# A change to a kernel

A Trainium2 kernel in Tile for eight cores. Each change is traced through the code before it is run; then its result is given, and at the end why.

## The reference

~~~python
import numpy as np
import jax
import jax.numpy as jnp
def _softmax(x, axis=-1):
    return jax.nn.softmax(x, axis=axis)
def _gelu(x):
    return jax.nn.gelu(x, approximate=True)
def _silu(x):
    return jax.nn.silu(x)
def _sigmoid(x):
    return jax.nn.sigmoid(x)
def _layernorm(x, axis=-1, eps=1e-05):
    m = jnp.mean(x, axis=axis, keepdims=True)
    v = jnp.var(x, axis=axis, keepdims=True)
    return (x - m) / jnp.sqrt(v + eps)
def _scatter_add(tgt, idx, src, axis=0):
    return tgt.at[idx].add(src)
def _segment_sum(src, seg, n):
    return jax.ops.segment_sum(src, seg, n)
kernel_name = 'mk_adj_preln_d1_adj_r2_d2340b'
def setup_float32(seed: int=0):
    np.random.seed(seed)
    _w = jnp.asarray
    def _rec_inputs():
        import jax
        import jax.numpy as jnp
        _gk = jax.random.key(0)
        x = -0.0005207 + 1.001 * jax.random.normal(jax.random.fold_in(_gk, 1), (8192, 128), jnp.float32)
        _a = jax.random.bernoulli(jax.random.fold_in(_gk, 2), 0.000244141, (8192, 8192))
        _a = jnp.logical_or(_a, jnp.swapaxes(_a, -1, -2))
        _a = jnp.logical_or(_a, jnp.eye(8192, dtype=bool))
        _af = _a.astype(jnp.float32)
        _af = _af * jax.random.uniform(jax.random.fold_in(_gk, 3), (8192, 8192), jnp.float32, 0.05, 1)
        adj = _af
        return (x, adj)
    x, adj = _rec_inputs()
    def _L0_gnn_setup():
        import jax, jax.numpy as jnp
        import numpy as np
        N = 4096
        D_IN = 128
        D_OUT = 128
        key = jax.random.key(0)
        k1, k2, k3 = jax.random.split(key, 3)
        x = jax.random.normal(k1, (N, D_IN), dtype=jnp.float32)
        adj = jax.random.uniform(k2, (N, N), dtype=jnp.float32)
        W = jax.random.normal(k3, (D_OUT, D_IN), dtype=jnp.float32) * (1.0 / np.sqrt(D_IN))
        return {'x': x, 'adj': adj, 'W': W}
    _L0_gnn_all = _L0_gnn_setup()
    _L0_gnn_in = {k: v for k, v in _L0_gnn_all.items() if k in ('W',)}
    del _L0_gnn_all
    return {'x': x, 'adj': adj, 'L0_gnn_W': _L0_gnn_in['W']}
def reference_float32(x, adj, L0_gnn_W):
    import jax
    import jax.numpy as jnp
    def _L0_gnn_ref(x, adj, W):
        import jax, jax.numpy as jnp
        import numpy as np
        N = 4096
        D_IN = 128
        D_OUT = 128
        A_hat = adj + jnp.eye(adj.shape[0], dtype=adj.dtype)
        d_inv_sqrt = jnp.sum(A_hat, axis=1) ** (-0.5)
        A_norm = d_inv_sqrt[:, None] * A_hat * d_inv_sqrt[None, :]
        support = x @ W.T
        out = A_norm @ support
        return jax.nn.relu(out)
    h = jnp.maximum(_layernorm(x, axis=-1), 0.0)
    x = x + _L0_gnn_ref(h, adj, L0_gnn_W)
    return x
_drawn_inputs = setup_float32
def setup_float32(seed=0):
    import zlib
    import numpy as np
    out = dict(_drawn_inputs(seed))
    spreads = {}
    factors = {}
    for name, (base, spread) in spreads.items():
        noise = np.random.default_rng([zlib.crc32(name.encode()), seed]).standard_normal(out[name].shape)
        drawn = base * np.exp(spread * noise) if base else spread * noise
        out[name] = jnp.asarray(drawn.astype(out[name].dtype))
    for name, factor in factors.items():
        out[name] = (out[name] * factor).astype(out[name].dtype)
    return out
def setup_inputs():
    return {k: jnp.asarray(v).astype(jnp.bfloat16) for k, v in setup_float32(0).items()}
def reference(**inputs):
    out = reference_float32(**{k: v.astype(jnp.float32) for k, v in inputs.items()})
    return jax.tree.map(lambda v: v.astype(jnp.bfloat16), out)
~~~

## The kernel

This version passes the check below.

~~~python
import concourse.bass as bass
from concourse import mybir
from concourse.masks import make_identity
F32 = mybir.dt.float32
BF = mybir.dt.bfloat16
U32 = mybir.dt.uint32
ACTF = mybir.ActivationFunctionType
ALU = mybir.AluOpType
ENG = mybir.EngineType
N = 8192
D = 128
R = 8
ROWS = N // R
NT = ROWS // 32
CA = 1600
EPS = 1e-5
UNITS = [2] * 15 + [1, 1]
LAG = 2
def input_shard_spec():
    s = ("core_a", "core_b", "hbm")
    return {"x": (s, None), "adj": (s, None)}
def kernel(tc, ins, outs):
    nc = tc.nc
    x, adj, w = ins["x"], ins["adj"], ins["L0_gnn_W"]
    out = outs[0]
    ne = len(UNITS)
    starts = [sum(UNITS[:e]) for e in range(ne)]
    unit_of = [e for e in range(ne) for _ in range(UNITS[e])]
    with (
        tc.sbuf_pool(name="big", bufs=1) as big,
        tc.psum_pool(name="ps", bufs=1) as ps,
        tc.psum_pool(name="ps2", bufs=2) as ps2,
    ):
        at = big.tile([128, NT, ROWS], U32, name="at")
        h_all = big.tile([128, NT, 2, D], BF, name="h_all")
        xin = big.tile([128, 8, 2048], BF, name="xin")
        gath = xin[:, 0:4, :].rearrange("p t x -> p (t x)").rearrange("p (r f z) -> p r f z", r=R, f=2)
        d_in = [big.tile([128, UNITS[e], 2], F32, name=f"d_in{e}") for e in range(ne)]
        d_out = [big.tile([16, UNITS[e], 2], F32, name=f"d_out{e}") for e in range(ne)]
        d_sq = [big.tile([16, UNITS[e], 2], F32, name=f"d_sq{e}") for e in range(ne)]
        ident = big.tile([128, 128], F32, name="ident")
        identb = big.tile([128, 128], BF, name="identb")
        sel = big.tile([128, 32], F32, name="sel")
        zero = big.tile([128, 512], BF, name="zero")
        xs = big.tile([128, 16, D], BF, name="xs")
        hs = big.tile([128, 16, D], BF, name="hs")
        st = big.tile([128, 16, 6], F32, name="st")
        mv = big.tile([128, 16, 2], F32, name="mv")
        rs = big.tile([128, 16], F32, name="rs")
        nb = big.tile([128, 16], F32, name="nb")
        wsb = big.tile([128, D], BF, name="wsb")
        wt = big.tile([128, D], BF, name="wt")
        pa = big.tile([128, NT], F32, name="pa")
        pd = big.tile([128, NT], F32, name="pd")
        junk_a = big.tile([128, CA], BF, name="junk_a")
        junk_d = big.tile([128, (2048 - CA) // 2], BF, name="junk_d")
        d32 = big.tile([32, 32], F32, name="d32")
        d_nat = big.tile([128, 2, 4], F32, name="d_nat")
        dh_nat = big.tile([128, 8, D], BF, name="dh_nat")
        oT = big.tile([128, ROWS], BF, name="oT")
        yv = big.tile([128, 2, 512], F32, name="yv")
        o_sb = big.tile([128, 2, 512], BF, name="o_sb")
        acc = [ps.tile([128, 512], F32, name=f"acc{k}") for k in range(2)]
        with (
            tc.collective(
                replica_groups=[list(range(R))],
                shared_outs=[h_all[:], gath] + [t[:] for t in d_in],
                sems=ne + 3,
            ) as cc,
            tc.manual_schedule(),
        ):
            make_identity(nc, ident[:])
            xp = x.rearrange("(g c a e) d -> g a c (e d)", g=8, c=4, a=16)
            for g in range(8):
                nc.gpsimd.dma_start(
                    xs[16 * g : 16 * g + 16, 0:8, :].rearrange("a (c e) d -> a c (e d)", e=2), xp[g]
                )
            for f in range(2):
                nc.scalar.dma_start(
                    xs[:, 8 + 4 * f : 12 + 4 * f, :],
                    x[512 * f : 512 * f + 512].rearrange("(p u) d -> p u d", u=4),
                )
            nc.scalar.dma_start(wsb[:], w[:, :])
            nc.vector.memset(zero[:], 0.0)
            x_units = {}
            def load(u):
                xt = xin[:, 2 * (u % 4) : 2 * (u % 4) + 2, :]
                for q in range(4):
                    nc.sync.dma_start(
                        xt[32 * q : 32 * q + 32],
                        adj[64 * u : 64 * u + 64, 2048 * q : 2048 * q + 2048].rearrange(
                            "(t b) x -> b t x", b=32
                        ),
                    )
                x_units[u] = xt
            def group(t):
                xt = x_units[t // 2]
                v = xt[:, t % 2, :]
                nc.vector.transpose(
                    out=at[:, :, 32 * t : 32 * t + 32],
                    in_=v.bitcast(U32).rearrange("p (s c a) -> p c s a", s=2, a=16),
                )
                n = (2048 - CA) // 2
                nc.scalar.activation(
                    out=junk_a[:], in_=v[:, 0:CA], func=ACTF.Copy, accum_out=pa[:, t : t + 1]
                )
                nc.vector.scalar_tensor_tensor(
                    out=junk_d[:],
                    in0=v[:, CA : CA + n],
                    scalar=1.0,
                    in1=v[:, CA + n : 2048],
                    op0=ALU.mult,
                    op1=ALU.add,
                    accum_out=pd[:, t : t + 1],
                )
            def layernorm(lo):
                for k in range(lo, lo + 8):
                    nc.vector.bn_stats(out=st[:, k, :], in_=xs[:, k, :])
                for k in range(lo, lo + 8):
                    nc.vector.bn_aggr(out=mv[:, k, :], in_=st[:, k, :])
                s = slice(lo, lo + 8)
                nc.vector.tensor_scalar(
                    out=rs[:, s], in0=mv[:, s, 1], scalar1=EPS, scalar2=None, op0=ALU.add
                )
                nc.scalar.activation(out=rs[:, s], in_=rs[:, s], func=ACTF.Sqrt)
                nc.vector.reciprocal(out=rs[:, s], in_=rs[:, s])
                nc.vector.scalar_tensor_tensor(
                    out=nb[:, s], in0=mv[:, s, 0], scalar=-1.0, in1=rs[:, s], op0=ALU.mult, op1=ALU.mult
                )
                for k in range(lo, lo + 8):
                    nc.gpsimd.tensor_scalar(
                        out=hs[:, k, :],
                        in0=xs[:, k, :],
                        scalar1=rs[:, k : k + 1],
                        scalar2=nb[:, k : k + 1],
                        op0=ALU.mult,
                        op1=ALU.add,
                    )
                nc.vector.tensor_scalar(
                    out=hs[:, s, :], in0=hs[:, s, :], scalar1=0.0, scalar2=None, op0=ALU.max
                )
            rowsum_ps = {}
            def combine(e):
                p = ps2.tile([16, UNITS[e], 2], F32, name="comb")
                s = slice(starts[e], starts[e] + UNITS[e])
                for par in range(2):
                    for k, part in enumerate((pa, pd)):
                        nc.tensor.matmul(
                            p[:, :, par], lhsT=sel[:, par::2], rhs=part[:, s], start=k == 0, stop=k == 1
                        )
                rowsum_ps[e] = p
            def invsqrt(e):
                nc.scalar.activation(out=d_sq[e][:], in_=rowsum_ps[e][:], func=ACTF.Sqrt, bias=1.0)
                nc.vector.reciprocal(out=d_out[e][:], in_=d_sq[e][:])
            def send_d(e):
                inc = cc.remote_dma_broadcast_einops(
                    d_in[e][:].rearrange("p t e -> p (t e)"),
                    d_out[e][:].rearrange("p t e -> p (t e)"),
                    remote_sem=cc.sems[e],
                    repeat="R a f -> S (R a) f",
                )
                cc.wait_inc(cc.sems[e], inc, acquire=[d_in[e][:]])
            def scale(e):
                s, n = starts[e], UNITS[e]
                if e >= ne - 2:
                    for k in range(n):
                        for par in range(2):
                            hv = h_all[:, s + k, par, :]
                            nc.vector.tensor_scalar(
                                out=hv, in0=hv, scalar1=d_in[e][:, k, par : par + 1], scalar2=None, op0=ALU.mult
                            )
                else:
                    hv = h_all[:, s : s + n].rearrange("p t e d -> p (t e) d")
                    dv = d_in[e][:].rearrange("p t e -> p (t e)").unsqueeze(2)
                    nc.gpsimd.tensor_tensor(
                        out=hv, in0=hv, in1=dv.to_broadcast([128, 2 * n, D]), op=ALU.mult
                    )
            atb = at[:].rearrange("p c i -> p (c i)").bitcast(BF).rearrange("p (c i e) -> p c e i", c=NT, e=2)
            def mm(c, par, i0, i1, stop=False):
                while i0 < i1:
                    bank = i0 // 512
                    hi = min(i1, 512 * bank + 512)
                    nc.tensor.matmul(
                        acc[bank][:, i0 - 512 * bank : hi - 512 * bank],
                        lhsT=h_all[:, c, par, :],
                        rhs=atb[:, c, par, i0:hi],
                        start=False,
                        stop=stop,
                        skip_group_check=True,
                    )
                    i0 = hi
            done = [[False] * ne for _ in range(ne)]
            def main(je, ie, i_bank=None, stop=False):
                blocks = [b for b in range(ie + 1) if not done[je][b]]
                if not blocks:
                    return
                runs = []
                for b in blocks:
                    lo, hi = 32 * starts[b], 32 * (starts[b] + UNITS[b])
                    if runs and runs[-1][1] == lo:
                        runs[-1][1] = hi
                    else:
                        runs.append([lo, hi])
                    done[je][b] = True
                for k in range(UNITS[je]):
                    for par in range(2):
                        for lo, hi in runs:
                            mm(starts[je] + k, par, lo, hi)
            for u in range(4):
                load(u)
            nc.gpsimd.tensor_copy(identb[:], ident[:])
            nc.gpsimd.tensor_add(sel[:], ident[:, 0:32], ident[:, 32:64])
            nc.gpsimd.tensor_add(sel[:], sel[:], ident[:, 64:96])
            nc.gpsimd.tensor_add(sel[:], sel[:], ident[:, 96:128])
            wps = ps2.tile([128, D], BF, name="wps")
            nc.tensor.transpose(wps[:], wsb[:], identb[:])
            for k in range(2):
                nc.tensor.matmul(acc[k][:], lhsT=zero[:, 0:128], rhs=zero[:], start=True, stop=False, skip_group_check=True)
            pending = None
            for t in range(NT):
                e = unit_of[t]
                group(t)
                if t % 2 == 1 and t // 2 + 4 < NT // 2:
                    load(t // 2 + 4)
                if t == 0:
                    nc.vector.tensor_copy(wt[:], wps[:])
                if t == 1:
                    layernorm(0)
                    inc = cc.remote_dma_broadcast_einops(
                        h_all[:].rearrange("p c e d -> p (c e d)"),
                        hs[:, 0:8, :].rearrange("p k d -> p (k d)"),
                        remote_sem=cc.sems[ne],
                        repeat="R (g a) f -> S (R a) (g f)",
                        sizes={"g": 8, "a": 16},
                    )
                    cc.wait_inc(cc.sems[ne], inc, acquire=[h_all[:]])
                if t == 8:
                    layernorm(8)
                if pending is not None:
                    invsqrt(pending)
                    send_d(pending)
                    if pending - 1 >= 0:
                        scale(pending - 1)
                    pending = None
                if t == starts[e] + UNITS[e] - 1:
                    combine(e)
                    last = e == ne - 1
                    if last:
                        invsqrt(e)
                        send_d(e)
                    else:
                        pending = e
                    if e >= LAG:
                        main(e - LAG, e)
                        if e % 2 == 1 or last:
                            for je in range(e - LAG):
                                main(je, e)
            dps = ps2.tile([32, 32], F32, name="comb")
            nc.tensor.matmul(dps[:], lhsT=pa[:], rhs=sel[:], start=True, stop=False)
            nc.tensor.matmul(dps[:], lhsT=pd[:], rhs=sel[:], start=False, stop=True)
            nc.scalar.activation(out=d32[:], in_=dps[:], func=ACTF.Sqrt, bias=1.0)
            nc.vector.reciprocal(out=d32[:], in_=d32[:])
            for f in range(2):
                nc.scalar.dma_start(
                    d_nat[:, f, :], d32[16 * f : 16 * f + 16, :]
                )
            scale(ne - 2)
            main(ne - 2, ne - 1)
            nc.gpsimd.tensor_tensor(
                out=dh_nat[:],
                in0=hs[:, 8:16, :],
                in1=d_nat[:].rearrange("p f u -> p (f u)").unsqueeze(2).to_broadcast([128, 8, D]),
                op=ALU.mult,
            )
            for f in range(2):
                for u in range(4):
                    nc.tensor.matmul(
                        acc[f][:, u::4],
                        lhsT=dh_nat[:, 4 * f + u, :],
                        rhs=identb[:],
                        start=False,
                        stop=False,
                        skip_group_check=True,
                    )
            scale(ne - 1)
            for f in range(2):
                k0 = starts[ne - 1]
                for k in range(UNITS[ne - 1]):
                    for par in range(2):
                        mm(k0 + k, par, 512 * f, 512 * f + 512, stop=(k == UNITS[ne - 1] - 1 and par == 1))
                if f == 0:
                    nc.scalar.copy(out=oT[:, 0:512], in_=acc[0][:])
                else:
                    nc.vector.tensor_copy(oT[:, 512:1024], acc[1][:])
            for f in range(2):
                y = ps.tile([128, 4, D], F32, name=f"y{f}")
                for u in range(4):
                    nc.tensor.matmul(
                        y[:, u, :], lhsT=oT[:, 512 * f + u : 512 * f + 512 : 4], rhs=wt[:], start=u == 0, stop=u == 3,
                        skip_group_check=True,
                    )
                yf = yv[:, f, :].rearrange("p (u d) -> p u d", u=4)
                nc.vector.tensor_tensor(
                    out=yf, in0=y[:], in1=d_nat[:, f, :].unsqueeze(2).to_broadcast([128, 4, D]), op=ALU.mult
                )
                nc.vector.scalar_tensor_tensor(
                    out=o_sb[:, f, :],
                    in0=yv[:, f, :],
                    scalar=0.0,
                    in1=xs[:, 8 + 4 * f : 12 + 4 * f, :].rearrange("p u d -> p (u d)"),
                    op0=ALU.max,
                    op1=ALU.add,
                )
                inc = cc.remote_dma_broadcast_einops(
                    gath[:, :, f, :],
                    o_sb[:, f, :],
                    remote_sem=cc.sems[ne + 1 + f],
                    repeat="R p f -> S p R f",
                )
                cc.wait_inc(cc.sems[ne + 1 + f], inc, acquire=[gath[:, :, f, :]])
            for f in range(2):
                nc.sync.dma_start(
                    out.rearrange("(r f p u) d -> f p r (u d)", r=R, f=2, u=4)[f], gath[:, :, f, :]
                )
~~~

## The check

Each version is built for the chip and then run in the instruction-level simulator with its race detector on. The run must end, and the outputs must be finite and agree with the reference within bounds. A version can fail by a data race, a semaphore race, a deadlock, NaN or inf, wrong values, a read of memory that it has not written, or a refusal by the build. The simulator fills memory that was never written with NaN and refuses most reads of bytes that still belong to an earlier tile. Tile gives a tile its slot at its first write; tiles of one tag take their slots in the order in which the code first writes them, while other ready work may be reordered; a deadlock over slots is found when the kernel is built.

## Change 1, to the kernel above

~~~diff
--- before.py
+++ after.py
@@ -12,9 +12,9 @@
 R = 8
 ROWS = N // R
 NT = ROWS // 32
-CA = 1600
+CA = 1664
 EPS = 1e-5
-UNITS = [2] * 15 + [1, 1]
+UNITS = [4, 4] + [2] * 11 + [1, 1]
 LAG = 2
 def input_shard_spec():
     s = ("core_a", "core_b", "hbm")
@@ -33,8 +33,8 @@
     ):
         at = big.tile([128, NT, ROWS], U32, name="at")
         h_all = big.tile([128, NT, 2, D], BF, name="h_all")
-        xin = big.tile([128, 8, 2048], BF, name="xin")
-        gath = xin[:, 0:4, :].rearrange("p t x -> p (t x)").rearrange("p (r f z) -> p r f z", r=R, f=2)
+        xin = [big.tile([128, 4, 2048], BF, name=f"xin{k}") for k in range(2)]
+        gath = xin[1][:].rearrange("p t x -> p (t x)").rearrange("p (r f z) -> p r f z", r=R, f=2)
         d_in = [big.tile([128, UNITS[e], 2], F32, name=f"d_in{e}") for e in range(ne)]
         d_out = [big.tile([16, UNITS[e], 2], F32, name=f"d_out{e}") for e in range(ne)]
         d_sq = [big.tile([16, UNITS[e], 2], F32, name=f"d_sq{e}") for e in range(ne)]
@@ -42,24 +42,27 @@
         identb = big.tile([128, 128], BF, name="identb")
         sel = big.tile([128, 32], F32, name="sel")
         zero = big.tile([128, 512], BF, name="zero")
-        xs = big.tile([128, 16, D], BF, name="xs")
-        hs = big.tile([128, 16, D], BF, name="hs")
-        st = big.tile([128, 16, 6], F32, name="st")
-        mv = big.tile([128, 16, 2], F32, name="mv")
-        rs = big.tile([128, 16], F32, name="rs")
-        nb = big.tile([128, 16], F32, name="nb")
+        xp = big.tile([128, 8, D], BF, name="xp")
+        xn = big.tile([128, 2, 4 * D], BF, name="xn")
+        hs = big.tile([128, 8, D], BF, name="hs")
+        st = big.tile([128, 8, 6], F32, name="st")
+        mv = big.tile([128, 8, 2], F32, name="mv")
+        rs = big.tile([128, 8], F32, name="rs")
+        nb = big.tile([128, 8], F32, name="nb")
+        hT = big.tile([128, ROWS], BF, name="hT")
+        hw = big.tile([128, 8, D], BF, name="hw")
         wsb = big.tile([128, D], BF, name="wsb")
         wt = big.tile([128, D], BF, name="wt")
         pa = big.tile([128, NT], F32, name="pa")
         pd = big.tile([128, NT], F32, name="pd")
         junk_a = big.tile([128, CA], BF, name="junk_a")
-        junk_d = big.tile([128, (2048 - CA) // 2], BF, name="junk_d")
-        d32 = big.tile([32, 32], F32, name="d32")
+        junk_d = big.tile([128, 1024], BF, name="junk_d")
+        d32 = big.tile([16, 2, 32], F32, name="d32")
         d_nat = big.tile([128, 2, 4], F32, name="d_nat")
-        dh_nat = big.tile([128, 8, D], BF, name="dh_nat")
         oT = big.tile([128, ROWS], BF, name="oT")
         yv = big.tile([128, 2, 512], F32, name="yv")
         o_sb = big.tile([128, 2, 512], BF, name="o_sb")
+        y = [ps.tile([128, 4, D], F32, name=f"y{k}") for k in range(2)]
         acc = [ps.tile([128, 512], F32, name=f"acc{k}") for k in range(2)]
         with (
             tc.collective(
@@ -70,75 +73,70 @@
             tc.manual_schedule(),
         ):
             make_identity(nc, ident[:])
-            xp = x.rearrange("(g c a e) d -> g a c (e d)", g=8, c=4, a=16)
-            for g in range(8):
-                nc.gpsimd.dma_start(
-                    xs[16 * g : 16 * g + 16, 0:8, :].rearrange("a (c e) d -> a c (e d)", e=2), xp[g]
-                )
-            for f in range(2):
-                nc.scalar.dma_start(
-                    xs[:, 8 + 4 * f : 12 + 4 * f, :],
-                    x[512 * f : 512 * f + 512].rearrange("(p u) d -> p u d", u=4),
-                )
+            xv = x.rearrange("(g c a e) d -> c g a (e d)", g=8, c=4, a=16)
+            for c in range(4):
+                nc.scalar.dma_start(xp[:, 2 * c : 2 * c + 2, :].rearrange("p e d -> p (e d)"), xv[c])
             nc.scalar.dma_start(wsb[:], w[:, :])
             nc.vector.memset(zero[:], 0.0)
-            x_units = {}
-            def load(u):
-                xt = xin[:, 2 * (u % 4) : 2 * (u % 4) + 2, :]
+            def slots(t, n):
+                if t >= NT - 2:
+                    return xin[0][:, t - NT + 2 : t - NT + 2 + n, :]
+                return xin[(t // 4) % 2][:, t % 4 : t % 4 + n, :]
+            def slot(t):
+                return slots(t, 1)[:, 0, :]
+            def load(t0, n):
+                xt = slots(t0, n)
                 for q in range(4):
                     nc.sync.dma_start(
                         xt[32 * q : 32 * q + 32],
-                        adj[64 * u : 64 * u + 64, 2048 * q : 2048 * q + 2048].rearrange(
+                        adj[32 * t0 : 32 * t0 + 32 * n, 2048 * q : 2048 * q + 2048].rearrange(
                             "(t b) x -> b t x", b=32
                         ),
                     )
-                x_units[u] = xt
-            def group(t):
-                xt = x_units[t // 2]
-                v = xt[:, t % 2, :]
-                nc.vector.transpose(
-                    out=at[:, :, 32 * t : 32 * t + 32],
-                    in_=v.bitcast(U32).rearrange("p (s c a) -> p c s a", s=2, a=16),
-                )
-                n = (2048 - CA) // 2
+            def sums(t, ca):
+                v = slot(t)
+                n = (2048 - ca) // 2
                 nc.scalar.activation(
-                    out=junk_a[:], in_=v[:, 0:CA], func=ACTF.Copy, accum_out=pa[:, t : t + 1]
+                    out=junk_a[:, 0:ca], in_=v[:, 0:ca], func=ACTF.Copy, accum_out=pa[:, t : t + 1]
                 )
                 nc.vector.scalar_tensor_tensor(
-                    out=junk_d[:],
-                    in0=v[:, CA : CA + n],
+                    out=junk_d[:, 0:n],
+                    in0=v[:, ca : ca + n],
                     scalar=1.0,
-                    in1=v[:, CA + n : 2048],
+                    in1=v[:, ca + n : 2048],
                     op0=ALU.mult,
                     op1=ALU.add,
                     accum_out=pd[:, t : t + 1],
                 )
-            def layernorm(lo):
-                for k in range(lo, lo + 8):
-                    nc.vector.bn_stats(out=st[:, k, :], in_=xs[:, k, :])
-                for k in range(lo, lo + 8):
+            def flip(t):
+                nc.vector.transpose(
+                    out=at[:, :, 32 * t : 32 * t + 32],
+                    in_=slot(t).bitcast(U32).rearrange("p (s c a) -> p c s a", s=2, a=16),
+                )
+            def layernorm():
+                for k in range(8):
+                    nc.vector.bn_stats(out=st[:, k, :], in_=xp[:, k, :])
+                for k in range(8):
                     nc.vector.bn_aggr(out=mv[:, k, :], in_=st[:, k, :])
-                s = slice(lo, lo + 8)
                 nc.vector.tensor_scalar(
-                    out=rs[:, s], in0=mv[:, s, 1], scalar1=EPS, scalar2=None, op0=ALU.add
-                )
-                nc.scalar.activation(out=rs[:, s], in_=rs[:, s], func=ACTF.Sqrt)
-                nc.vector.reciprocal(out=rs[:, s], in_=rs[:, s])
+                    out=rs[:], in0=mv[:, :, 1], scalar1=EPS, scalar2=None, op0=ALU.add
+                )
+                nc.scalar.activation(out=rs[:], in_=rs[:], func=ACTF.Sqrt)
+                nc.vector.reciprocal(out=rs[:], in_=rs[:])
                 nc.vector.scalar_tensor_tensor(
-                    out=nb[:, s], in0=mv[:, s, 0], scalar=-1.0, in1=rs[:, s], op0=ALU.mult, op1=ALU.mult
-                )
-                for k in range(lo, lo + 8):
-                    nc.gpsimd.tensor_scalar(
+                    out=nb[:], in0=mv[:, :, 0], scalar=-1.0, in1=rs[:], op0=ALU.mult, op1=ALU.mult
+                )
+                for k in range(8):
+                    eng = nc.gpsimd if k < 2 else nc.vector
+                    eng.tensor_scalar(
                         out=hs[:, k, :],
-                        in0=xs[:, k, :],
+                        in0=xp[:, k, :],
                         scalar1=rs[:, k : k + 1],
                         scalar2=nb[:, k : k + 1],
                         op0=ALU.mult,
                         op1=ALU.add,
                     )
-                nc.vector.tensor_scalar(
-                    out=hs[:, s, :], in0=hs[:, s, :], scalar1=0.0, scalar2=None, op0=ALU.max
-                )
+                nc.vector.tensor_scalar(out=hs[:], in0=hs[:], scalar1=0.0, scalar2=None, op0=ALU.max)
             rowsum_ps = {}
             def combine(e):
                 p = ps2.tile([16, UNITS[e], 2], F32, name="comb")
@@ -206,116 +204,139 @@
                     for par in range(2):
                         for lo, hi in runs:
                             mm(starts[je] + k, par, lo, hi)
-            for u in range(4):
-                load(u)
+            def own_degrees(f, eng):
+                dps = ps2.tile([16, 32], F32, name="comb")
+                s = slice(16 * f, 16 * f + 16)
+                nc.tensor.matmul(dps[:], lhsT=pa[:, s], rhs=sel[:], start=True, stop=False)
+                nc.tensor.matmul(dps[:], lhsT=pd[:, s], rhs=sel[:], start=False, stop=True)
+                nc.scalar.activation(out=d32[:, f, :], in_=dps[:], func=ACTF.Sqrt, bias=1.0)
+                nc.vector.reciprocal(out=d32[:, f, :], in_=d32[:, f, :])
+                eng.dma_start(d_nat[:, f, :], d32[:, f, :])
+            def self_term(f):
+                hv = hw[:, 4 * f : 4 * f + 4, :]
+                nc.gpsimd.tensor_tensor(
+                    out=hv, in0=hv, in1=d_nat[:, f, :].unsqueeze(2).to_broadcast([128, 4, D]), op=ALU.mult
+                )
+                nc.tensor.matmul(
+                    y[f][:], lhsT=identb[:], rhs=hv, start=True, stop=False, skip_group_check=True
+                )
+            nc.scalar.activation(out=rs[0:1, 0:1], in_=zero[0:1, 0:1], func=ACTF.Sqrt)
+            load(0, 1)
+            load(1, 1)
+            for t in (2, 4, 6):
+                load(t, 2)
             nc.gpsimd.tensor_copy(identb[:], ident[:])
             nc.gpsimd.tensor_add(sel[:], ident[:, 0:32], ident[:, 32:64])
             nc.gpsimd.tensor_add(sel[:], sel[:], ident[:, 64:96])
             nc.gpsimd.tensor_add(sel[:], sel[:], ident[:, 96:128])
-            wps = ps2.tile([128, D], BF, name="wps")
-            nc.tensor.transpose(wps[:], wsb[:], identb[:])
+            tp = ps.tile([128, 8, 128], BF, name="tp")
+            nc.tensor.transpose(tp[:, 0, :], wsb[:], identb[:])
             for k in range(2):
                 nc.tensor.matmul(acc[k][:], lhsT=zero[:, 0:128], rhs=zero[:], start=True, stop=False, skip_group_check=True)
+            layernorm()
+            nc.vector.tensor_copy(wt[:], tp[:, 0, :])
+            inc = cc.remote_dma_broadcast_einops(
+                h_all[:].rearrange("p c e d -> p (c e d)"),
+                hs[:].rearrange("p k d -> p (k d)"),
+                remote_sem=cc.sems[ne],
+                repeat="R (g a) f -> S (R a) (g f)",
+                sizes={"g": 8, "a": 16},
+            )
+            cc.wait_inc(cc.sems[ne], inc, acquire=[h_all[:]])
+            for k in range(8):
+                nc.tensor.transpose(tp[:, k, :], hs[:, k, :], identb[:])
             pending = None
             for t in range(NT):
                 e = unit_of[t]
-                group(t)
-                if t % 2 == 1 and t // 2 + 4 < NT // 2:
-                    load(t // 2 + 4)
-                if t == 0:
-                    nc.vector.tensor_copy(wt[:], wps[:])
-                if t == 1:
-                    layernorm(0)
-                    inc = cc.remote_dma_broadcast_einops(
-                        h_all[:].rearrange("p c e d -> p (c e d)"),
-                        hs[:, 0:8, :].rearrange("p k d -> p (k d)"),
-                        remote_sem=cc.sems[ne],
-                        repeat="R (g a) f -> S (R a) (g f)",
-                        sizes={"g": 8, "a": 16},
-                    )
-                    cc.wait_inc(cc.sems[ne], inc, acquire=[h_all[:]])
-                if t == 8:
-                    layernorm(8)
+                if t < NT - 1:
+                    sums(t, CA)
+                    flip(t)
+                else:
+                    sums(t, 1024)
+                if t == 3:
+                    hv = hT[:].rearrange("p (g c a z) -> p c g a z", g=8, c=4, a=16)
+                    for c in range(4):
+                        nc.scalar.copy(
+                            out=hv[:, c], in_=tp[:, 2 * c : 2 * c + 2, :].rearrange("p z (g a) -> p g a z", g=8)
+                        )
+                    for f in range(2):
+                        for u in range(4):
+                            nc.tensor.matmul(
+                                y[f][:, u, :],
+                                lhsT=hT[:, 512 * f + u : 512 * f + 512 : 4],
+                                rhs=wt[:],
+                                start=u == 0,
+                                stop=u == 3,
+                                skip_group_check=True,
+                            )
+                        nc.scalar.copy(out=hw[:, 4 * f : 4 * f + 4, :], in_=y[f][:])
+                if t % 2 == 1 and t + 8 < NT:
+                    load(t + 7, 2)
                 if pending is not None:
                     invsqrt(pending)
                     send_d(pending)
                     if pending - 1 >= 0:
                         scale(pending - 1)
                     pending = None
+                if t == 18:
+                    own_degrees(0, nc.gpsimd)
+                if t == 22:
+                    self_term(0)
+                if t == NT - 2:
+                    for f in range(2):
+                        nc.sync.dma_start(
+                            xn[:, f, :], x[512 * f : 512 * f + 512].rearrange("(p u) d -> p (u d)", u=4)
+                        )
                 if t == starts[e] + UNITS[e] - 1:
                     combine(e)
                     last = e == ne - 1
                     if last:
                         invsqrt(e)
                         send_d(e)
+                        own_degrees(1, nc.sync)
+                        flip(t)
                     else:
                         pending = e
                     if e >= LAG:
-                        main(e - LAG, e)
-                        if e % 2 == 1 or last:
-                            for je in range(e - LAG):
-                                main(je, e)
-            dps = ps2.tile([32, 32], F32, name="comb")
-            nc.tensor.matmul(dps[:], lhsT=pa[:], rhs=sel[:], start=True, stop=False)
-            nc.tensor.matmul(dps[:], lhsT=pd[:], rhs=sel[:], start=False, stop=True)
-            nc.scalar.activation(out=d32[:], in_=dps[:], func=ACTF.Sqrt, bias=1.0)
-            nc.vector.reciprocal(out=d32[:], in_=d32[:])
-            for f in range(2):
-                nc.scalar.dma_start(
-                    d_nat[:, f, :], d32[16 * f : 16 * f + 16, :]
-                )
+                        for je in range(e - LAG, -1, -1):
+                            main(je, e)
             scale(ne - 2)
             main(ne - 2, ne - 1)
-            nc.gpsimd.tensor_tensor(
-                out=dh_nat[:],
-                in0=hs[:, 8:16, :],
-                in1=d_nat[:].rearrange("p f u -> p (f u)").unsqueeze(2).to_broadcast([128, 8, D]),
-                op=ALU.mult,
-            )
-            for f in range(2):
-                for u in range(4):
-                    nc.tensor.matmul(
-                        acc[f][:, u::4],
-                        lhsT=dh_nat[:, 4 * f + u, :],
-                        rhs=identb[:],
-                        start=False,
-                        stop=False,
-                        skip_group_check=True,
-                    )
+            self_term(1)
             scale(ne - 1)
             for f in range(2):
                 k0 = starts[ne - 1]
                 for k in range(UNITS[ne - 1]):
                     for par in range(2):
                         mm(k0 + k, par, 512 * f, 512 * f + 512, stop=(k == UNITS[ne - 1] - 1 and par == 1))
-                if f == 0:
-                    nc.scalar.copy(out=oT[:, 0:512], in_=acc[0][:])
-                else:
-                    nc.vector.tensor_copy(oT[:, 512:1024], acc[1][:])
             for f in range(2):
-                y = ps.tile([128, 4, D], F32, name=f"y{f}")
+                o = 512 * f
+                nc.scalar.copy(out=oT[:, o : o + 256], in_=acc[f][:, 0:256])
+                nc.vector.tensor_copy(oT[:, o + 256 : o + 512], acc[f][:, 256:512])
                 for u in range(4):
                     nc.tensor.matmul(
-                        y[:, u, :], lhsT=oT[:, 512 * f + u : 512 * f + 512 : 4], rhs=wt[:], start=u == 0, stop=u == 3,
+                        y[f][:, u, :], lhsT=oT[:, o + u : o + 512 : 4], rhs=wt[:], start=False, stop=u == 3,
                         skip_group_check=True,
                     )
-                yf = yv[:, f, :].rearrange("p (u d) -> p u d", u=4)
-                nc.vector.tensor_tensor(
-                    out=yf, in0=y[:], in1=d_nat[:, f, :].unsqueeze(2).to_broadcast([128, 4, D]), op=ALU.mult
-                )
-                nc.vector.scalar_tensor_tensor(
-                    out=o_sb[:, f, :],
-                    in0=yv[:, f, :],
-                    scalar=0.0,
-                    in1=xs[:, 8 + 4 * f : 12 + 4 * f, :].rearrange("p u d -> p (u d)"),
-                    op0=ALU.max,
-                    op1=ALU.add,
-                )
+                if f == 0:
+                    for u in range(4):
+                        nc.scalar.activation(
+                            out=yv[:, f, 128 * u : 128 * u + 128], in_=y[f][:, u, :], func=ACTF.Relu,
+                            scale=d_nat[:, f, u : u + 1],
+                        )
+                    nc.vector.tensor_tensor(out=o_sb[:, f, :], in0=yv[:, f, :], in1=xn[:, f, :], op=ALU.add)
+                else:
+                    nc.vector.tensor_tensor(
+                        out=yv[:, f, :].rearrange("p (u d) -> p u d", u=4),
+                        in0=y[f][:],
+                        in1=d_nat[:, f, :].unsqueeze(2).to_broadcast([128, 4, D]),
+                        op=ALU.mult,
+                    )
+                    nc.vector.scalar_tensor_tensor(
+                        out=o_sb[:, f, :], in0=yv[:, f, :], scalar=0.0, in1=xn[:, f, :], op0=ALU.max, op1=ALU.add
+                    )
                 inc = cc.remote_dma_broadcast_einops(
-                    gath[:, :, f, :],
-                    o_sb[:, f, :],
-                    remote_sem=cc.sems[ne + 1 + f],
-                    repeat="R p f -> S p R f",
+                    gath[:, :, f, :], o_sb[:, f, :], remote_sem=cc.sems[ne + 1 + f], repeat="R p f -> S p R f"
                 )
                 cc.wait_inc(cc.sems[ne + 1 + f], inc, acquire=[gath[:, :, f, :]])
             for f in range(2):
~~~

### Trace

1. Hunks, in order.
- `CA` becomes 1664; `UNITS` becomes 4,4, eleven 2s, 1,1.
- `xin` is split into two tiles of 4 slots, and `gath` becomes all of `xin[1]`.
- `xs` and `dh_nat` go. `xp`, `xn`, `hT` and `hw` come; `hs`, `st`, `mv`, `rs`, `nb` halve; `junk_d` grows; `d32` becomes [16,2,32]; `y` moves to the front.
- The x loads now run on the scalar queue.
- `slots`, `slot`, `load(t0, n)`, `sums` and `flip` replace `load(u)` and `group`. `layernorm` covers 8 blocks.
- `own_degrees` and `self_term` are new. `tp` replaces `wps`. The broadcast of h moves before the loop.
- Main loop: t == 3 builds `hT` and `hw`; loads are `load(t + 7, 2)`; own degrees come at t == 18 and in the last unit; `main` runs over every je at each unit.
- Tail: `self_term(1)`, split copies to `oT`, accumulation into `y`, and a Relu path for f = 0.

2. Unit arithmetic. 4+4+22+1+1 = 32 = NT and ne = 15. Starts are 0, 4, 8, 10, ..., 28, 30, 31. Semaphores number ne + 3 = 18, with top index ne + 1 + 1 = 16, so all are in range.

3. SBUF bytes per partition. `at` 131072, `h_all` 16384 and `xin` 32768 give 180224. `ident`, `identb`, `sel` and `zero` add 1920: 182144. `xp`, `xn` and `hs` add 6144: 188288. `st`, `mv`, `rs` and `nb` add 320: 188608. `hT` and `hw` add 4096: 192704. `wsb` and `wt` add 512, `pa` and `pd` 256: 193472. `junk_a` 3328 and `junk_d` 2048: 198848. `d32` 256 and `d_nat` 32: 199136. `oT`, `yv` and `o_sb` add 8192: 207328. The 45 small d tiles at 32 B add 1440: 208768. The Trainium skill's SBUF page leaves about 208 KiB. It fits by about 4,000 B.

4. PSUM banks. `y0`, `y1`, `acc0`, `acc1` take four, `tp` (8*128*2 = 2048 B) one, and `comb` with two buffers two: 7 of 8.

5. Slots of adjacency tiles, by hand. `return xin[(t // 4) % 2][:, t % 4 : t % 4 + n, :]`, except that `t >= NT - 2` gives `xin[0][:, t - NT + 2 ...]`. Tiles 0-3 are in xin[0] slots 0-3 and tiles 4-7 in xin[1]. Initial loads are 0, 1, (2,3), (4,5), (6,7): all eight slots, each once.

6. First trips: at t = 1, after `sums(1)` and `flip(1)`, `load(8, 2)` goes to xin[0] slots 0,1, which held tiles 0,1, both already read. At t = 3, `load(10, 2)` replaces 2,3. A middle trip: t = 17, `load(24, 2)`; 24 // 4 = 6, even, so xin[0] slots 0,1, replacing 16,17, both read. Sound.

7. Last trips. t = 19 loads 26,27 into xin[0] slots 2,3. t = 21 loads 28,29 into xin[1] slots 0,1 over 20,21. t = 23: 23 + 8 = 31 < 32, so `load(30, 2)` is issued. `slots(30, 2)` takes the special branch: xin[0] slots 0,1. Who is there? Tiles 24,25 from step 6. Have they been read? `sums(24)` and `flip(24)` are traced at t = 24, after this load.

8. Does some line close that? `slot(24)` is `slots(24, 1)`; 24 >= 30 is false, so it yields xin[0] slot 0. No second buffer or reload exists for 24. In traced order the bytes are write 24, write 30, read "24". Tile's dependencies follow the trace: the second write waits for the first (write after write), and the reads at t = 24, 25 wait for the second. Everything is ordered, so no race is reported. The reads simply see rows 960-1023 of the local adjacency in place of rows 768-831.

9. Consequence. `at[:, :, 768:832]` receives the transposes of tiles 30,31, and `pa`/`pd` columns 24,25 hold their sums. Those 64 output rows per core, 512 of 8192, aggregate other nodes' neighbours. The degrees of those nodes are also wrong in `d_in` on every core. The values stay finite, since the substitute rows are real adjacency data. Tiles 30,31 themselves are later read correctly.

10. Size of the error. A row has roughly five nonzero entries averaging about 0.5, and a degree with the identity of about 3.6. The aggregate is then a few tenths beside an x of size 1. A sixteenth of the rows carries an unrelated aggregate, with single elements off by several tenths and more. The bound is not printed, but rounding to bf16 is far smaller.

11. `own_degrees`: `pa[:, s]` transposed times `sel` gives [16,32], row 32t+b. Its 512 values go to `d_nat[:, f, :]` as 128 x 4 in the same order, matching node 4p+u. At t = 18 tiles 0-15 are done. Holds.

12. `hT` order: block k = 2c+z and partition (g,a) is node 128g+32c+2a+z, which is "(g c a z)". `tp[:, 0, :]` is rewritten after the copy to `wt` in trace order. In `y[f]`, only u = 0 starts; the skill's PSUM page says the start clears the whole bank's bits, so u = 1..3 overwrite. Later `self_term` starts over 512 columns and the tail adds with start=False, giving d*(acc W' + d*hW'). Sound.

13. Main coverage: at unit e, pending e-1 has triggered `scale(e-2)`, and `main` takes je <= e-2. For e = 14, `scale(12)` comes first, and `flip(31)` precedes `main`. Units 13 and 14 are finished in the tail.

14. `gath` against tiles 28,29: a peer sends its output only after this core's last degrees, which follow the reads of xin[1]. That explains the redirect of tiles 30,31, which otherwise is the source of step 8. Operand checks: GpSimd touches only SBUF in `layernorm` and `self_term`; the PSUM reads are on ScalarE and VectorE.

15. Weighing: the only fault found is certain on every schedule. `load(30, 2)` at t = 23 destroys tiles 24,25 before they are read, with ordered accesses and finite data. The build and the race detector have nothing to stop on, so the comparison with the reference is expected to fail. The remaining doubt is a loose bound.

Verdict before the run: it gives wrong values (chance of passing: 7 in 100).

### Result

The version gave wrong values.

~~~text
AssertionError: relative error 4.981931e-02 > 2e-2
assert 0.049819312348040615 < 0.02
~~~

## Trying a fix

Steps 7 to 9 found this fault: the relative error 4.981931e-02 against 2e-2 fits wrong aggregates in one row of sixteen, from `load(30, 2)` at t = 23. A repair that keeps step 14's redirect away from `gath` must trace that load after tile 25's last read.

~~~diff
--- before.py
+++ after.py
@@ -271,6 +271,8 @@
                             )
                         nc.scalar.copy(out=hw[:, 4 * f : 4 * f + 4, :], in_=y[f][:])
-                if t % 2 == 1 and t + 8 < NT:
+                if t % 2 == 1 and t + 10 < NT:
                     load(t + 7, 2)
+                if t == NT - 7:
+                    load(NT - 2, 2)
                 if pending is not None:
                     invsqrt(pending)
~~~

The regular loads now end at t = 21 with tiles 28,29. Tiles 30,31 are loaded at t = 25, after `sums(25)` and `flip(25)`, so each tile is still read once from its own data. The load waits for readers of tiles 24,25, which need nothing behind it on the sync queue. No space changes. A smaller numerical fault could be hidden by the old error, but the remaining index arithmetic agrees. Chance of passing: 93 in 100.

The patched version passed the check.

The run confirms that reading tiles 24 and 25 before tiles 30 and 31 are loaded restores the values; the patched version was not run on a chip. The patch cures the fault and keeps the redirect and the ring of two tiles. It gives up two iterations of lead on the last load, from t = 23 to t = 25. The forecast's "read once" is loose arithmetic: `sums` reads each tile on two engines and `flip` reads it again.

## Why change 1 failed

The deciding rule is that the load that refills a slot must be traced after the last read of the tile in it, because Tile's ordering follows the trace and keeps whichever order it gives. In the earlier kernel each `load(t // 2 + 4)` reused the slot pair whose unit had just been read, which protected these lines. A chip executing the failing order would also compute wrong values.

The trace in hindsight. The forecast was right, by the real cause; steps 7 and 8 decided it. Step 2 is false in "top index ne + 1 + 1 = 16": with ne = 15 the index is 17, still inside 18 semaphores. Step 1 is false in "The x loads now run on the scalar queue": the `xn` loads use `nc.sync.dma_start`; the `xp` loads use the scalar queue. The result settles the doubt left in steps 10 and 15 about a loose bound: the error is about two and a half times the bound, and the patched version, which changes only when tiles 30 and 31 are loaded, passes.

To carry over. When a change alters which slot of a ring a load fills, or where that load is traced, recompute for each load which tile holds the target slot and whether its last read is traced before that load.
